# A change to a kernel

A Trainium2 kernel in raw Bass. Each change is traced through the code before it is run; then its result is given, and at the end why.

## The inputs

From the reference program:

~~~python
kernel_name = 'mk_adaln_d1_jaxref_r4_19d30b'
~~~

The reference program's inputs, by name, type and shape:

~~~text
L0_attn_x: float32 [1, 4096, 256]
L0_attn_W_attn: float32 [256, 768]
L0_attn_W_proj: float32 [256, 256]
L0_ffn_W: float32 [256, 256]
L0_ffn_b: float32 [256]
L0_ffn_lora_down: float32 [4, 100]
L0_ffn_lora_up: float32 [50, 4]
L0_ffn_down_aux: float32 [100, 256]
L0_ffn_up_aux: float32 [256, 50]
L0_c: float32 [1, 256]
L0_wmod: float32 [256, 1536]
~~~

## The kernel

This version passes the check below. Parts that the changes do not touch are left out, as marked.

~~~python
import concourse.bass as bass
from concourse import mybir
from contextlib import ExitStack
def kernel_body(nc, x, w_attn, w_proj, ffn_wT, ffn_b, lora_downT, lora_upT, down_aux, up_auxT,
                            cond_cols, w_mod, ident_in, causal_in, decay_rows, decay_cols, out):
    fp32 = mybir.dt.float32
    bf16 = mybir.dt.bfloat16
    ALU = mybir.AluOpType
    ACT = mybir.ActivationFunctionType
    AX_X = mybir.AxisListType.X
    P = 128
    T, C = x.shape
    CH = C // P
    NT = T // P
    NH, HD = 16, 16
    PARTS = 3
    PAIRS = [(0, 0), (0, 1), (0, 2), (1, 0), (1, 1), (2, 0)]
    SROWS = len(PAIRS) * HD
    G = 4
    GT = G * P
    NG = NT // G
    EPS = 1e-5
    BANK = 512
    CW = 2 * BANK
    RING = 3
    WIN = 5
    VR = 8
    SCORE_SCALE = -0.25
    def chunks(i):
        return -(-(i + 1) * P // CW)
    def chunk_keys(i, c):
        n = (i + 1) * P
        return max(0, n - CW * (c + 1)), n - CW * c
    def blocks(i):
        return min(WIN, i + 1)
    def jobs(i):
        nb = blocks(i)
        return [(0, min(3, nb))] + ([(3, nb)] if nb > 3 else [])
    NCMAX = chunks(NT - 1)
    first_multi = min(i for i in range(NT) if chunks(i) > 1)
    chunk_base = [0]
    for i in range(NT):
        chunk_base.append(chunk_base[-1] + NH * chunks(i))
    BY_ACT = [False, True, False]
    def count_units(i, q, s, kind):
        sel = [r for r in range(3) if BY_ACT[r] == kind]
        return q * len(sel) + sum(1 for r in sel if r < s)
    PER_TILE = {k: count_units(0, NH // 3, NH % 3, k) for k in (False, True)}
    unit_base = {k: [i * PER_TILE[k] for i in range(NT + 1)] for k in (False, True)}
    jobs_base = {k: [0] for k in (False, True)}
    alljobs_base = [0]
    for i in range(NT):
        for k in (False, True):
            jobs_base[k].append(jobs_base[k][-1] + len(jobs(i)) * PER_TILE[k])
        alljobs_base.append(alljobs_base[-1] + len(jobs(i)) * NH)
    class Unit:
        def __init__(self, i, q, s):
            self.i, self.q, self.s = i, q, s
            self.h = q * 3 + s
            self.nc = chunks(i)
            self.buf = (i * NH + s) % RING
            self.by_act = BY_ACT[s]
            self.jobs = jobs(i)
        def chunk(self, c):
            return self.h * self.nc + (chunk_base[self.i] + c)
        def units(self):
            return self.h + self.i * NH
        def kind_units(self):
            return count_units(self.i, self.q, self.s, self.by_act) + unit_base[self.by_act][self.i]
        def evacs(self, kind):
            return count_units(self.i, self.q, self.s, kind) * len(self.jobs) + jobs_base[kind][self.i]
        def slot(self):
            return (self.s - 1) % 3
        def groups_before_reuse(self):
            if isinstance(self.h, int) and self.h < 2:
                return self.i * GROUPS
            return self.q + (self.i * GROUPS + 1 + (self.s - 1) // 3)
        def all_jobs(self):
            return self.h * len(self.jobs) + alljobs_base[self.i]
        def back(self, lag):
            if isinstance(self.q, int):
                h = self.h - lag
                i = self.i
                if h < 0:
                    h, i = h + NH, i - 1
                return Unit(i, h // 3, h % 3) if i >= 0 else None
            s = self.s - lag
            return Unit(self.i, self.q + s // 3, s % 3)
    PEEL = 4
    def tile_units(eng, i, body):
        for h in range(PEEL):
            body(Unit(i, h // 3, h % 3), h)
        with eng.Fori(0, (NH - PEEL) // 3) as k:
            for r in range(3):
                s = PEEL + r
                body(Unit(i, k + s // 3, s % 3), None)
    TLAG = 2
    GROUPS = 1 + (NH - 1) // 3
    def paired(eng, n, body):
        for g in (0, 1):
            body(g, g, 0, g, n - 1 - g)
        with eng.Fori(1, n // 2 - 1) as k:
            for b in range(2):
                body(k * 2 + b, b, k, 2, 2)
        for g in (n - 2, n - 1):
            body(g, g % 2, g // 2, 2, n - 1 - g)
    parts_d = nc.dram_tensor("parts_d", [PARTS, 2, C, T], bf16, kind="Internal").ap()
    v_d = nc.dram_tensor("v_d", [T, C], fp32, kind="Internal").ap()
    y_d = nc.dram_tensor("y_d", [T, C], fp32, kind="Internal").ap()
    x_tiles = x.rearrange("(t p) c -> p t c", p=P)
# ... lines 111 to 114 left out
    with ctx:
        def sb(name, shape, dt, scope=ctx):
            return scope.enter_context(nc.sbuf_tensor(name, shape, dt))
        def sem(name):
            return ctx.enter_context(nc.semaphore(name))
        k_stack = sb("k_stack", [SROWS, NH, T], bf16)
        ident = sb("ident", [P, P], fp32)
        ident_b = sb("ident_b", [P, P], bf16)
        causal = sb("causal", [P, P], bf16)
# ... lines 124 to 153 left out
        with s1:
# ... lines 155 to 187 left out
            pt_ps = s1.enter_context(nc.psum_tensor("pt_ps", [P, CH, GT], fp32))
            kq_ps = s1.enter_context(nc.psum_tensor("kq_ps", [P, 4, GT], fp32))
            v_ps = s1.enter_context(nc.psum_tensor("v_ps", [P, G, C], fp32))
            w_ps = kq_ps
            KQ_OFF = [C, C + P, 0, P]
            SHIFT_A, SCALE_A, SHIFT_B, SCALE_B = range(4)
            MOD_OF = [0, 1, 3, 4]
            wa_d = w_attn.rearrange("(h p) n -> p h n", p=P)
            PE_MOD, PE_BIAS, PE_A2, PE_A3, PE_LW, PE_FB = range(1, 7)
            V_EPS, V_SIL, V_SH, V_BIAS, V_A2, V_A3, V_WF, V_DONE = 2, 7, 13, 22, 27, 28, 30, 36
            block = s1.enter_context(nc.Block())
            @block.sync
            def _(sp):
                for dst, src in ((cnd[:], cond_cols), (wmod_t, w_mod.rearrange("(h p) n -> p h n", p=P)),
                                 (wa, wa_d), (ident[:], ident_in)):
                    sp.dma_start(dst, src).then_inc(w_loaded, 16)
                def load_x(g, b):
                    sp.dma_start(xs[:, b], x_tiles[:, bass.ds(g * G, G), :]).then_inc(x_loaded[b], 16)
                load_x(0, 0)
                load_x(1, 1)
                for dst, src in ((wp_g[:], w_proj.rearrange("(h p) n -> p h n", p=P)),
                                 (wf_g[:], ffn_wT.rearrange("(h p) n -> p h n", p=P)),
                                 (ld_t[:], lora_downT), (lu_t[:], lora_upT), (da_t[:], down_aux),
                                 (ua_t[:], up_auxT), (b_row[:], ffn_b), (causal[:], causal_in)):
                    sp.dma_start(dst, src).then_inc(aux_loaded, 16)
                def body(g, b, k, first, last):
                    tok = bass.ds(g * GT, GT)
                    if last >= 2:
                        sp.wait_ge(xn_ready, g + 1)
                        load_x(g + 2, b)
                    for n, ready in ((0, high_ready), (None, v_out), (1, mid_ready), (2, low_ready)):
                        sp.wait_ge(ready, g + 1)
                        if n is None:
                            sp.dma_start(v_tiles[:, bass.ds(g * G, G), :], v_sb).then_inc(v_stored[b], 16)
                            continue
                        for kq in range(2):
                            sp.dma_start(parts_d[n, kq].rearrange("(m p) t -> p m t", p=P)[:, :, tok],
                                         part[n][:, 2 * kq:2 * kq + 2, :]).then_inc(parts_stored[b], 16)
                    sp.wait_ge(parts_stored[b], (k + 1) * 96)
                    for j, (_, kp) in enumerate(PAIRS):
                        sp.dma_start(k_stack[HD * j:HD * (j + 1), :, tok],
                                     parts_d[kp, 0, :, tok].rearrange("(h d) t -> d h t", d=HD)).then_inc(k_loaded, 16)
                for g in range(NG):
                    body(g, g % 2, g // 2, min(g, 2), min(NG - 1 - g, 2))
                sp.wait_ge(k_loaded, 16 * len(PAIRS) * NG)
                for b in range(2):
                    sp.wait_ge(v_stored[b], 16 * (NG // 2))
            @block.scalar
            def _(act):
                act.wait_ge(w_loaded, 64)
                nc.scalar.activation(tmp_c[:], cnd[:], ACT.Exp, scale=-1.0).then_inc(a_step, 1)
                act.wait_ge(v_step, V_EPS)
                def std(g, b):
                    act.wait_ge(stats_ready, g + 1)
                    nc.scalar.activation(sd[:, b, :], mv[:, b, :, 1], ACT.Sqrt, bias=eps_t[:, 0:1]).then_inc(std_ready, 1)
                def half_hT(g, b):
                    act.wait_ge(xnT_ready, g + 1)
                    nc.scalar.copy(hT[b][:, 0, :], pt_ps[:, 0, :]).then_inc(hT_by_act, 1)
                std(0, 0)
                act.wait_ge(v_step, V_BIAS)
                half_hT(0, 0)
                std(1, 1)
                def body(g, b, k, first, last):
                    if first >= 2:
                        act.wait_ge(low_ready, g - 1)
                    elif first == 0:
                        act.wait_ge(v_step, V_DONE)
                    for m in range(4):
                        act.wait_ge(kq_ready, g * 4 + (m + 1))
                        nc.scalar.activation(kq32[:, b, m, :], kq_ps[:, m, :], ACT.Identity, bias=kq_bias[:, m:m + 1]
                                             ).then_inc(kq_out, 1)
                    if last >= 1:
                        if first >= 1:
                            act.wait_ge(v_ready, g)
                        half_hT(g + 1, 1 - b)
                    if first >= 1:
                        act.wait_ge(parts_stored[1 - b], (k + b) * 96)
                    act.wait_ge(kq_out, g * 4 + 4)
                    nc.scalar.copy(part[0][:], kq32[:, b]).then_inc(high_ready, 1)
                    if last >= 2:
                        std(g + 2, b)
                    act.wait_ge(rest1_ready, g + 1)
                    nc.scalar.copy(part[1][:], kq32[:, b]).then_inc(mid_ready, 1)
                paired(act, NG, body)
            @block.gpsimd
            def _(pool):
                def body(g, b, k, first, last):
                    pool.wait_ge(mid_ready, g + 1)
                    nc.gpsimd.tensor_tensor(part[2][:], kq32[:, b], part[1][:], ALU.subtract).then_inc(low_ready, 1)
                paired(pool, NG, body)
            steps = [0]
            @block.vector
            def _(dve):
                def step(ins):
                    steps[0] += 1
                    ins.then_inc(v_step, 1)
                    return steps[0]
                def serial(ins):
                    dve.wait_ge(v_step, step(ins))
# ... lines 287 to 293 left out
                for cc in range(CH):
                    n = step(nc.vector.tensor_scalar(sil_bc[:, cc, :], ones_t[:], sil[:, cc:cc + 1], None, ALU.mult))
                assert n == V_SIL
                dve.wait_ge(pe_step, PE_MOD)
                serial(nc.vector.tensor_copy(mod_c[:], w_ps[:, 2, 0:8].rearrange("p (v h) -> p v h", h=CH)))
                g2 = gates[:].rearrange("p a c -> p (a c)")
                s2 = gsign.rearrange("p a c -> p (a c)")
                serial(nc.vector.tensor_copy(g2, w_ps[:, 0, :]))
                for a, v in ((0, SHIFT_A), (1, SHIFT_B)):
                    for cc in range(CH):
                        n = step(nc.vector.tensor_scalar(sh_bc[:, a, cc, :], ones_t[:], mod_c[:, v, cc:cc + 1], None, ALU.mult))
                assert n == V_SH
                for v in (SCALE_A, SCALE_B):
                    serial(nc.vector.tensor_scalar_add(mod_c[:, v, :], mod_c[:, v, :], 1.0))
                dve.wait_ge(pe_step, PE_BIAS)
                for cc in range(CH):
                    step(nc.vector.tensor_scalar(wa_f[:, cc, 0:C], wa[:, cc, 0:C], mod_c[:, SCALE_A, cc:cc + 1],
                                                 SCORE_SCALE, ALU.mult, ALU.mult))
                    step(nc.vector.tensor_scalar(wa_f[:, cc, C:3 * C], wa[:, cc, C:3 * C],
                                                 mod_c[:, SCALE_A, cc:cc + 1], None, ALU.mult))
                step(nc.vector.tensor_copy(kq_bias[:, 0:2], w_ps[:, 2, 0:2]))
                step(nc.vector.tensor_scalar(kq_bias[:, 2:4], w_ps[:, 2, 2:4], SCORE_SCALE, None, ALU.mult))
                serial(nc.vector.tensor_copy(v_bias[:], w_ps[:, 1, 0:C]))
                assert steps[0] == V_BIAS
                serial(nc.vector.tensor_scalar(s2, g2, 0.0, 2.0, ALU.is_ge, ALU.mult))
                serial(nc.vector.tensor_scalar_add(s2, s2, -1.0))
                serial(nc.vector.tensor_tensor(g2, g2, s2, ALU.mult))
                serial(nc.vector.scalar_tensor_tensor(g2, g2, 0.25, s2, ALU.max, ALU.mult))
                dve.wait_ge(pe_step, PE_A2)
                assert step(nc.vector.tensor_copy(a2_t[:], w_ps[0:4, 3, 0:C])) == V_A2
# ... lines 324 to 335 left out
                step(nc.vector.tensor_tensor(f_bias[:], w_ps[:, 0, 0:C], gates[:, 1, :], ALU.mult))
                serial(nc.vector.tensor_copy(ident_b[:], ident[:]))
                assert steps[0] == V_DONE
                def stats(g, b, k):
                    dve.wait_ge(x_loaded[b], (k + 1) * 16)
                    for t in range(G):
                        last = nc.vector.bn_stats(st6[:, b, t, :], xs[:, b, t, :])
                    last.then_inc(stat6_done, 1)
                def means(g, b):
                    for t in range(G):
                        last = nc.vector.bn_aggr(mv[:, b, t, :], st6[:, b, t, :])
                    last.then_inc(stats_ready, 1)
                def normalise(g, b):
                    dve.wait_ge(std_ready, g + 1)
                    nc.vector.reciprocal(rsd[:, b, :], sd[:, b, :]).then_inc(rstd_done, 1)
                    dve.wait_ge(rstd_done, g + 1)
                    for t in range(G):
                        last = nc.vector.tensor_scalar(xn[:, t, :], xs[:, b, t, :], mv[:, b, t, 0:1],
                                                       rsd[:, b, t:t + 1], ALU.subtract, ALU.mult)
                    last.then_inc(xn_ready, 1)
                def half_hT(g, b):
                    dve.wait_ge(xnT_ready, g + 1)
                    nc.vector.tensor_copy(hT[b][:, 1, :], pt_ps[:, 1, :]).then_inc(hT_by_dve, 1)
# ... lines 359 to 367 left out
                def body(g, b, k, first, last):
                    if last >= 1:
                        dve.wait_ge(xnT_ready, g + 1)
                        dve.wait_ge(stats_ready, g + 2)
                        normalise(g + 1, 1 - b)
                    if last >= 2:
                        stats(g + 2, b, k + 1)
                    if last >= 1:
                        if first >= 1:
                            dve.wait_ge(v_ready, g)
                        if last >= 2:
                            dve.wait_ge(stat6_done, g + 3)
                        half_hT(g + 1, 1 - b)
                    if last >= 2:
                        means(g + 2, b)
                    dve.wait_ge(high_ready, g + 1)
                    nc.vector.tensor_tensor(kq32[:, b], kq32[:, b], part[0][:], ALU.subtract).then_inc(rest1_ready, 1)
                    dve.wait_ge(v_ready, g + 1)
                    if first >= 1:
                        dve.wait_ge(v_stored[1 - b], (k + b) * 16)
                    nc.vector.tensor_tensor(v_sb, v_ps[:], v_bias[:].unsqueeze(1).to_broadcast([P, G, C]),
                                            ALU.add).then_inc(v_out, 1)
                paired(dve, NG, body)
            @block.tensor
            def _(pe):
                pe.wait_ge(w_loaded, 64)
                pe.wait_ge(v_step, V_SIL)
                for a, v in ((0, 2), (1, 5)):
                    for cc in range(CH):
                        nc.tensor.matmul(w_ps[:, 0, C * a:C * (a + 1)], sil_bc[:, cc, :], wmod_t[:, cc, C * v:C * (v + 1)],
                                         start=(cc == 0), stop=(cc == CH - 1))
                for a, v in enumerate(MOD_OF):
                    for hf in range(CH):
                        for cc in range(CH):
                            last = nc.tensor.matmul(w_ps[:, 2, 2 * a + hf:2 * a + hf + 1],
                                                    wmod_t[:, cc, C * v + P * hf:C * v + P * (hf + 1)],
                                                    sil[:, cc:cc + 1], start=(cc == 0), stop=(cc == CH - 1))
                last.then_inc(pe_step, 1)
                pe.wait_ge(v_step, V_SH)
                for m in range(4):
                    for cc in range(CH):
                        nc.tensor.matmul(w_ps[:, 2, m:m + 1], wa[:, cc, KQ_OFF[m]:KQ_OFF[m] + P],
                                         mod_c[:, SHIFT_A, cc:cc + 1], start=(cc == 0), stop=(cc == CH - 1))
                for cc in range(CH):
                    last = nc.tensor.matmul(w_ps[:, 1, 0:C], sh_bc[:, 0, cc, :], wa[:, cc, 2 * C:3 * C],
                                            start=(cc == 0), stop=(cc == CH - 1))
                last.then_inc(pe_step, 1)
                pe.wait_ge(aux_loaded, 128)
                nc.tensor.matmul(w_ps[0:4, 3, 0:C], ld_t[:], da_t[:], start=True, stop=True).then_inc(pe_step, 1)
                pe.wait_ge(v_step, V_A2)
                nc.tensor.matmul(w_ps[0:50, 3, 0:C], lu_t[:], a2_t[:], start=True, stop=True).then_inc(pe_step, 1)
                pe.wait_ge(v_step, V_A3)
                for cc in range(CH):
                    last = nc.tensor.matmul(w_ps[:, 3, C * cc:C * (cc + 1)], a3_t[:, P * cc:P * (cc + 1)], ua_t[:],
                                            start=True, stop=True)
                last.then_inc(pe_step, 1)
                pe.wait_ge(v_step, V_WF)
                for cc in range(CH):
                    nc.tensor.matmul(w_ps[:, 0, 0:C], sh_bc[:, 1, cc, :], wf_g[:, cc, :], start=(cc == 0), stop=False)
                nc.tensor.matmul(w_ps[:, 0, 0:C], ones_t[0:1, :], b_row[:], start=False, stop=True).then_inc(pe_step, 1)
                pe.wait_ge(v_step, V_DONE)
                def transposes(g):
                    pe.wait_ge(xn_ready, g + 1)
                    for t in range(G):
                        for cc in range(CH):
                            last = nc.tensor.transpose(pt_ps[:, cc, P * t:P * (t + 1)], xn[:, t, P * cc:P * (cc + 1)], ident[:])
                    last.then_inc(xnT_ready, 1)
                transposes(0)
                def body(g, b, k, first, last):
                    pe.wait_ge(hT_by_act, g + 1)
                    pe.wait_ge(hT_by_dve, g + 1)
                    for m in range(4):
                        if first >= 1:
                            pe.wait_ge(kq_out, g * 4 + (m - 3))
                        for cc in range(CH):
                            mm = nc.tensor.matmul(kq_ps[:, m, :], wa_f[:, cc, KQ_OFF[m]:KQ_OFF[m] + P], hT[b][:, cc, :],
                                                  start=(cc == 0), stop=(cc == CH - 1))
                        mm.then_inc(kq_ready, 1)
                    if last >= 1:
                        transposes(g + 1)
                    if first >= 1:
                        pe.wait_ge(v_out, g)
                    for t in range(G):
                        for cc in range(CH):
                            mm = nc.tensor.matmul(v_ps[:, t, :], hT[b][:, cc, P * t:P * (t + 1)], wa_f[:, cc, 2 * C:3 * C],
                                                  start=(cc == 0), stop=(cc == CH - 1))
                    mm.then_inc(v_ready, 1)
# ... lines 455 to 462 left out
        job_ready = sem("job_ready")
        job_out = {False: sem("job_out_dve"), True: sem("job_out_act")}
        staged = sem("staged")
        group_done = sem("group_done")
        group_out = sem("group_out")
        back_ready = sem("back_ready")
        spread_ready = sem("spread_ready")
        weight_ready = sem("weight_ready")
        y_out = sem("y_out")
        y_stored = [sem(f"y_stored{b}") for b in range(2)]
        t_step = sem("t_step")
        zeroed = sem("zeroed")
        s2 = ExitStack()
        with s2:
            q_stack = sb("q_stack", [SROWS, 2, NH, 2 * P], bf16, s2)
            probs = sb("probs", [P, RING, CW], fp32, s2)
            probsT = sb("probsT", [P, RING, WIN, P], fp32, s2)
            vals = sb("vals", [P, VR, C], fp32, s2)
            dec_r = sb("dec_r", [P, WIN * P], fp32, s2)
            dec_c = sb("dec_c", [P, WIN, P], fp32, s2)
            TC = 32
            vstage0 = sb("vstage0", [P, WIN, 1, TC], fp32, s2)
            vstage = sb("vstage", [P, WIN, 3, TC], fp32, s2)
            yT_sb = sb("yT_sb", [3 * TC, GROUPS, P], fp32, s2)
            y_sb = sb("y_sb", [P, 2, C], fp32, s2)
            negmax = sb("negmax", [P, 2, NH, NCMAX], fp32, s2)
            sums = sb("sums", [P, 2, NH, NCMAX], fp32, s2)
            negtop = sb("negtop", [P, NH], fp32, s2)
            spread = sb("spread", [P, NH, NCMAX], fp32, s2)
            weight = sb("weight", [P, NH, NCMAX], fp32, s2)
            scaled = sb("scaled", [P, NH, NCMAX], fp32, s2)
            total = sb("total", [P, NH], fp32, s2)
            factor = sb("factor", [P, NH], fp32, s2)
            s_ps = s2.enter_context(nc.psum_tensor("s_ps", [P, RING, CW], fp32))
            t_ps = s2.enter_context(nc.psum_tensor("t_ps", [P, BANK], fp32))
            g_ps = s2.enter_context(nc.psum_tensor("g_ps", [P, BANK], fp32))
            block = s2.enter_context(nc.Block())
            @block.sync
            def _(sp):
                sp.dma_start(dec_r[:], decay_rows).then_inc(decay_loaded, 16)
                sp.dma_start(dec_c[:], decay_cols).then_inc(decay_loaded, 16)
                def store_y(i):
                    sp.wait_ge(y_out, i + 1)
                    sp.dma_start(y_tiles[:, i, :], y_sb[:, i % 2, :]).then_inc(y_stored[i % 2], 16)
                for m in range(NT // 2):
                    if m >= 2:
                        sp.wait_ge(chunk_ready, chunk_base[2 * m - 2])
                    for j, (qp, _) in enumerate(PAIRS):
                        sp.dma_start(q_stack[HD * j:HD * (j + 1), m % 2, :, :],
                                     parts_d[qp, 1, :, 2 * P * m:2 * P * (m + 1)].rearrange("(h d) t -> d h t", d=HD)
                                     ).then_inc(q_loaded[m % 2], 16)
                    if m >= VR // 2:
                        sp.wait_ge(staged, GROUPS * (2 * m - VR + WIN + 1))
                    sp.dma_start(vals[:, (2 * m) % VR:(2 * m) % VR + 2, :], v_tiles[:, 2 * m:2 * m + 2, :]
                                 ).then_inc(vals_loaded[m % 2], 16)
                    for i in (2 * m - 4, 2 * m - 3):
                        if i >= 0:
                            store_y(i)
                for i in range(NT - 4, NT):
                    store_y(i)
                for b in range(2):
                    sp.wait_ge(y_stored[b], 16 * (NT // 2))
            def score_chunk(pe, u, c):
                k0, k1 = chunk_keys(u.i, c)
                b = (chunk_base[u.i] + c + u.s * u.nc) % RING
                need = u.chunk(c) - (RING - 1)
                if not isinstance(need, int) or need > 0:
                    pe.wait_ge(exp_done, need)
                q = q_stack[:, (u.i // 2) % 2, u.h, P * (u.i % 2):P * (u.i % 2 + 1)]
                for o in range(0, k1 - k0, BANK):
                    n = min(BANK, k1 - k0 - o)
                    diag = c == 0 and k0 + o + n == k1
                    last = nc.tensor.matmul(s_ps[:, b, o:o + n], q, k_stack[:, u.h, k0 + o:k0 + o + n],
                                            start=True, stop=not diag)
                    if diag:
                        last = nc.tensor.matmul(s_ps[:, b, o + n - P:o + n], ident_b[:], causal[:], start=False, stop=True)
                last.then_inc(chunk_ready, 1)
            def transpose_job(pe, u, j):
                if j == 0:
                    if u.by_act:
                        pe.wait_ge(decayed, u.kind_units() + 1)
                    else:
                        pe.wait_ge(exp_done, u.chunk(0) + 1)
                prev = u if j > 0 else u.back(1)
                if prev is not None:
                    pe.wait_ge(job_out[prev.by_act], prev.evacs(prev.by_act) + (j if j > 0 else len(prev.jobs)))
                if j == 0 and isinstance(u.h, int) and u.h == 1 and u.i > 0:
                    pe.wait_ge(y_out, u.i)
                w0 = min(CW, (u.i + 1) * P)
                b0, b1 = u.jobs[j]
                for b in range(b0, b1):
                    lo = w0 - P * (blocks(u.i) - b)
                    last = nc.tensor.transpose(t_ps[:, P * (b - b0):P * (b - b0 + 1)], probs[:, u.buf, lo:lo + P], ident[:])
                last.then_inc(job_ready, 1)
            def group_heads(u):
                return [u] if isinstance(u.h, int) and u.h == 0 else [u.back(2), u.back(1), u]
            def values_group(pe, u):
                n = u.q + u.i * GROUPS
                after = Unit(u.i, u.q, u.s + 1)
                for kind in (False, True):
                    pe.wait_ge(job_out[kind], after.evacs(kind))
                pe.wait_ge(staged, n + 1)
                if not (isinstance(n, int) and n == 0):
                    pe.wait_ge(group_out, n)
                heads = group_heads(u)
                vs = vstage0 if len(heads) == 1 else vstage
                nb = blocks(u.i)
                for b in range(nb):
                    for j, v in enumerate(heads):
                        last = nc.tensor.matmul(g_ps[TC * j:TC * (j + 1), 0:P], vs[:, b, j, :],
                                                probsT[:, v.slot(), b, :], start=(b == 0), stop=(b == nb - 1))
                last.then_inc(group_done, 1)
            def turn_back(pe, i):
                last_t = Unit(i + 1, 0, 0) if i + 1 < NT else Unit(i, (NH - 1) // 3, (NH - 1) % 3)
                k = last_t.by_act
                pe.wait_ge(job_out[k], last_t.evacs(k) + len(last_t.jobs))
                pe.wait_ge(group_out, GROUPS * (i + 1))
                for g in range(GROUPS):
                    w = TC if g == 0 else 3 * TC
                    o = 0 if g == 0 else TC + 3 * TC * (g - 1)
                    last = nc.tensor.transpose(t_ps[:, o:o + w], yT_sb[0:w, g, :], ident[0:w, 0:w])
                last.then_inc(back_ready, 1)
            @block.tensor
            def _(pe):
                def body(u, peeled):
                    t = u.back(TLAG)
                    if peeled == 0 and u.i % 2 == 0:
                        pe.wait_ge(q_loaded[(u.i // 2) % 2], 96 * (u.i // 4 + 1))
                    score_chunk(pe, u, 0)
                    if peeled is None and u.s == 0:
                        values_group(pe, u.back(3))
                    if peeled == 2 and u.i > 0:
                        values_group(pe, Unit(u.i - 1, (NH - 1) // 3, 0))
                    if peeled == 3:
                        if u.i > 0:
                            turn_back(pe, u.i - 1)
                        values_group(pe, Unit(u.i, 0, 0))
                    if t is not None:
                        transpose_job(pe, t, 0)
                    if u.nc > 1:
                        score_chunk(pe, u, 1)
                    if t is not None and len(t.jobs) > 1:
                        transpose_job(pe, t, 1)
                    for c in range(2, u.nc):
                        score_chunk(pe, u, c)
                for i in range(NT):
                    tile_units(pe, i, body)
                for h in (NH - 2, NH - 1):
                    for j in range(2):
                        transpose_job(pe, Unit(NT - 1, h // 3, h % 3), j)
                values_group(pe, Unit(NT - 1, (NH - 1) // 3, 0))
                turn_back(pe, NT - 1)
            def evacuate(eng, u, j, by_act):
                if u is None or u.by_act != by_act or j >= len(u.jobs):
                    return
                if j == 0:
                    need = u.groups_before_reuse()
                    if not isinstance(need, int) or need > 0:
                        eng.wait_ge(group_done, need)
                eng.wait_ge(job_ready, u.all_jobs() + j + 1)
                b0, b1 = u.jobs[j]
                dst = probsT[:, u.slot(), b0:b1, :]
                src = t_ps[:, 0:P * (b1 - b0)].rearrange("p (b q) -> p b q", q=P)
                if by_act:
                    ins = nc.scalar.copy(dst, src)
                else:
                    d0 = WIN - blocks(u.i) + b0
                    ins = nc.vector.tensor_tensor(dst, src, dec_c[:, d0:d0 + b1 - b0, :], ALU.mult)
                ins.then_inc(job_out[by_act], 1)
            @block.scalar
            def _(act):
                def exponential(u, c):
                    k0, k1 = chunk_keys(u.i, c)
                    b = (chunk_base[u.i] + c + u.s * u.nc) % RING
                    act.wait_ge(max_ready, u.chunk(c) + 1)
                    par = u.i % 2
                    src = s_ps[:, b, 0:k1 - k0]
                    dst = src
                    if c == 0:
                        old = u.back(RING)
                        if old is not None:
                            act.wait_ge(job_ready, old.all_jobs() + len(old.jobs))
                        dst = probs[:, u.buf, 0:k1 - k0]
                    nc.scalar.activation(dst, src, ACT.Exp, bias=negmax[:, par, u.h, c:c + 1], scale=-1.0,
                                         accum_out=sums[:, par, u.h, c:c + 1]).then_inc(exp_done, 1)
                def weights(i):
                    act.wait_ge(spread_ready, i + 1 - first_multi)
                    n = chunks(i)
                    nc.scalar.activation(weight[:, :, 0:n], spread[:, :, 0:n], ACT.Exp).then_inc(weight_ready, 1)
                def body(u, peeled):
                    t = u.back(TLAG)
                    exponential(u, 0)
                    evacuate(act, t, 0, True)
                    if u.nc > 1:
                        exponential(u, 1)
                    evacuate(act, t, 1, True)
                    for c in range(2, u.nc):
                        exponential(u, c)
                    if peeled == 0 and u.i > 0 and chunks(u.i - 1) > 1:
                        weights(u.i - 1)
                for i in range(NT):
                    tile_units(act, i, body)
                end = Unit(NT - 1, NH // 3, NH % 3)
                for lag in range(TLAG, 0, -1):
                    for j in range(2):
                        evacuate(act, end.back(lag), j, True)
                weights(NT - 1)
            @block.gpsimd
            def _(pool):
                nc.gpsimd.memset(vstage0[:], 0.0).then_inc(zeroed, 1)
                nc.gpsimd.memset(vstage[:], 0.0).then_inc(zeroed, 1)
                pool.wait_ge(zeroed, 2)
                pool.wait_ge(decay_loaded, 32)
                def decay(u):
                    w0 = min(CW, (u.i + 1) * P)
                    n = P * blocks(u.i)
                    pool.wait_ge(exp_done, u.chunk(0) + 1)
                    p = probs[:, u.buf, w0 - n:w0]
                    nc.gpsimd.tensor_tensor(p, p, dec_r[:, WIN * P - n:], ALU.mult).then_inc(decayed, 1)
                def stage(i, q, heads):
                    nb = blocks(i)
                    kt = i + 1 - nb
                    vs, h = (vstage0, 0) if heads == 1 else (vstage, q * 3 + 1)
                    done = 0
                    while done < nb:
                        r = (kt + done) % VR
                        n = min(nb - done, VR - r)
                        src = vals[:, r:r + n, bass.ds(h * HD, heads * HD)].rearrange("p b (j d) -> p b j d", d=HD)
                        last = nc.gpsimd.tensor_copy(vs[:, done:done + n, :, 0:HD], src)
                        done += n
                    last.then_inc(staged, 1)
                def last_group(i):
                    pool.wait_ge(group_done, GROUPS * i + GROUPS - 1)
                    stage(i, GROUPS - 2, 3)
                def body(u, peeled):
                    if peeled == 0 and u.i > 0:
                        last_group(u.i - 1)
                    if peeled == 1:
                        if u.i % 2 == 0:
                            pool.wait_ge(vals_loaded[(u.i // 2) % 2], 16 * (u.i // 4 + 1))
                        stage(u.i, 0, 1)
                    if peeled is None and u.s == 1:
                        k = u.q - 1
                        pool.wait_ge(group_done, k + (GROUPS * u.i + 1))
                        stage(u.i, k, 3)
                    if u.by_act:
                        decay(u)
                for i in range(NT):
                    tile_units(pool, i, body)
                last_group(NT - 1)
            tsteps = [0]
            @block.vector
            def _(dve):
                dve.wait_ge(decay_loaded, 32)
                def serial(ins):
                    tsteps[0] += 1
                    ins.then_inc(t_step, 1)
                    dve.wait_ge(t_step, tsteps[0])
                def maximum(u, c):
                    k0, k1 = chunk_keys(u.i, c)
                    b = (chunk_base[u.i] + c + u.s * u.nc) % RING
                    dve.wait_ge(chunk_ready, u.chunk(c) + 1)
                    nc.vector.tensor_reduce(out=negmax[:, u.i % 2, u.h, c:c + 1], in_=s_ps[:, b, 0:k1 - k0],
                                            axis=AX_X, op=ALU.min).then_inc(max_ready, 1)
                def spreads(i):
                    n = chunks(i)
                    dve.wait_ge(max_ready, chunk_base[i + 1])
                    if i > first_multi:
                        dve.wait_ge(weight_ready, i - first_multi)
                    serial(nc.vector.tensor_reduce(out=negtop[:], in_=negmax[:, i % 2, :, 0:n], axis=AX_X, op=ALU.min))
                    nc.vector.tensor_tensor(spread[:, :, 0:n], negtop[:].unsqueeze(2).to_broadcast([P, NH, n]),
                                            negmax[:, i % 2, :, 0:n], ALU.subtract).then_inc(spread_ready, 1)
                def factors(i):
                    n = chunks(i)
                    dve.wait_ge(exp_done, chunk_base[i + 1])
                    if n == 1:
                        serial(nc.vector.reciprocal(factor[:], sums[:, i % 2, :, 0]))
                        return
                    dve.wait_ge(weight_ready, i + 1 - first_multi)
                    serial(nc.vector.tensor_tensor(scaled[:, :, 0:n], weight[:, :, 0:n], sums[:, i % 2, :, 0:n], ALU.mult))
                    serial(nc.vector.reduce_sum(total[:], scaled[:, :, 0:n], axis=AX_X))
                    serial(nc.vector.reciprocal(total[:], total[:]))
                    serial(nc.vector.tensor_tensor(factor[:], total[:], weight[:, :, 0], ALU.mult))
                def finish(i):
                    dve.wait_ge(back_ready, i + 1)
                    if i >= 2:
                        dve.wait_ge(y_stored[i % 2], 16 * (i // 2))
                    nc.vector.tensor_tensor(y_sb[:, i % 2, :].rearrange("p (h d) -> p h d", d=HD),
                                            t_ps[:].rearrange("p (h w) -> p h w", w=TC)[:, :, 0:HD],
                                            factor[:].unsqueeze(2).to_broadcast([P, NH, HD]), ALU.mult).then_inc(y_out, 1)
                def group_to_sb(u):
                    n = u.q + u.i * GROUPS
                    dve.wait_ge(group_done, n + 1)
                    if u.i > 0 and isinstance(u.h, int) and u.h == 0:
                        dve.wait_ge(back_ready, u.i)
                    w = TC * len(group_heads(u))
                    nc.vector.tensor_copy(yT_sb[0:w, u.q, :], g_ps[0:w, 0:P]).then_inc(group_out, 1)
                def body(u, peeled):
                    t = u.back(TLAG)
                    maximum(u, 0)
                    if peeled == 3 and u.i > 0:
                        finish(u.i - 1)
                    evacuate(dve, t, 0, False)
                    if u.nc > 1:
                        maximum(u, 1)
                    evacuate(dve, t, 1, False)
                    for c in range(2, u.nc):
                        maximum(u, c)
                    if u.i > 0:
                        if peeled == 0 and chunks(u.i - 1) > 1:
                            spreads(u.i - 1)
                        if peeled == 1:
                            factors(u.i - 1)
                        if peeled == 2:
                            group_to_sb(Unit(u.i - 1, (NH - 1) // 3, 0))
                    if peeled == 3:
                        group_to_sb(Unit(u.i, 0, 0))
                    if peeled is None and u.s == 0:
                        group_to_sb(u.back(3))
                for i in range(NT):
                    tile_units(dve, i, body)
                end = Unit(NT - 1, NH // 3, NH % 3)
                for lag in range(TLAG, 0, -1):
                    for j in range(2):
                        evacuate(dve, end.back(lag), j, False)
                group_to_sb(Unit(NT - 1, (NH - 1) // 3, 0))
                spreads(NT - 1)
                factors(NT - 1)
                finish(NT - 1)
        B3 = 2
        NB = NT // B3
        xy_loaded = [sem(f"xy_loaded{b}") for b in range(2)]
        yT_ready = sem("yT_ready")
        yT_out = sem("yT_out")
        att_ready = sem("att_ready")
        x2_done = sem("x2_done")
        var_ready = sem("var_ready")
        dev_ready = sem("dev_ready")
        n_ready = sem("n_ready")
        nT_ready = sem("nT_ready")
        nT_out = sem("nT_out")
        ff_ready = sem("ff_ready")
        biased = sem("biased")
        o_ready = sem("o_ready")
        o_stored = [sem(f"o_stored{b}") for b in range(2)]
        r_step = sem("r_step")
        s3 = ExitStack()
        with s3:
            x_sb = sb("x_sb", [P, 2, B3, C], fp32, s3)
            yy = sb("yy", [P, 2, B3, C], fp32, s3)
            yT = sb("yT", [P, 2, B3, CH, P], fp32, s3)
# ... lines 814 to 822 left out
            yT_ps = s3.enter_context(nc.psum_tensor("yT_ps", [P, 2, B3, CH, P], fp32))
            at_ps = s3.enter_context(nc.psum_tensor("at_ps", [P, 2, B3, C], fp32))
            nT_ps = s3.enter_context(nc.psum_tensor("nT_ps", [P, 2, B3, CH, P], fp32))
            ff_ps = s3.enter_context(nc.psum_tensor("ff_ps", [P, 2, B3, C], fp32))
            block = s3.enter_context(nc.Block())
            @block.sync
            def _(sp):
                def load(m):
                    sp.dma_start(yy[:, m % 2], y_tiles[:, B3 * m:B3 * (m + 1), :]).then_inc(xy_loaded[m % 2], 16)
                    sp.dma_start(x_sb[:, m % 2], x_tiles[:, B3 * m:B3 * (m + 1), :]).then_inc(xy_loaded[m % 2], 16)
                load(0)
                load(1)
                for m in range(NB):
                    if m + 2 < NB:
                        sp.wait_ge(x2_done, m + 1)
                        load(m + 2)
                    sp.wait_ge(o_ready, m + 1)
                    sp.dma_start(out_tiles[:, B3 * m:B3 * (m + 1), :], o_sb[:, m % 2]).then_inc(o_stored[m % 2], 16)
                for b in range(2):
                    sp.wait_ge(o_stored[b], 16 * (NB // 2))
            @block.tensor
            def _(pe):
                def half_a(m):
                    b = m % 2
                    pe.wait_ge(xy_loaded[b], 32 * (m // 2 + 1))
                    if m >= 2:
                        pe.wait_ge(yT_out, m - 1)
                    for t in range(B3):
                        for cc in range(CH):
                            last = nc.tensor.transpose(yT_ps[:, b, t, cc, :], yy[:, b, t, P * cc:P * (cc + 1)], ident[:])
                    last.then_inc(yT_ready, 1)
                    pe.wait_ge(yT_out, m + 1)
                    if m >= 2:
                        pe.wait_ge(x2_done, m - 1)
                    for t in range(B3):
                        for cc in range(CH):
                            last = nc.tensor.matmul(at_ps[:, b, t, :], yT[:, b, t, cc, :], wp_g[:, cc, :],
                                                    start=(cc == 0), stop=(cc == CH - 1))
                    last.then_inc(att_ready, 1)
                def half_b(m):
                    b = m % 2
                    pe.wait_ge(n_ready, m + 1)
                    if m >= 2:
                        pe.wait_ge(nT_out, m - 1)
                    for t in range(B3):
                        for cc in range(CH):
                            last = nc.tensor.transpose(nT_ps[:, b, t, cc, :], nrm[:, b, t, P * cc:P * (cc + 1)], ident[:])
                    last.then_inc(nT_ready, 1)
                    pe.wait_ge(nT_out, m + 1)
                    if m >= 2:
                        pe.wait_ge(o_ready, m - 1)
                    for t in range(B3):
                        for cc in range(CH):
                            last = nc.tensor.matmul(ff_ps[:, b, t, :], nT[:, b, t, cc, :], wf_g[:, cc, :],
                                                    start=(cc == 0), stop=(cc == CH - 1))
                    last.then_inc(ff_ready, 1)
                half_a(0)
                for m in range(NB):
                    if m + 1 < NB:
                        half_a(m + 1)
                    half_b(m)
            @block.scalar
            def _(act):
                def half_a(m):
                    b = m % 2
                    act.wait_ge(yT_ready, m + 1)
                    if m >= 2:
                        act.wait_ge(att_ready, m - 1)
                    nc.scalar.copy(yT[:, b], yT_ps[:, b]).then_inc(yT_out, 1)
                    act.wait_ge(var_ready, m + 1)
                    if m >= 2:
                        act.wait_ge(n_ready, m - 1)
                    nc.scalar.activation(sd3[:, b, :], mv3[:, b, :, 1], ACT.Sqrt, bias=eps_t[:, 0:1]).then_inc(dev_ready, 1)
                def half_b(m):
                    b = m % 2
                    act.wait_ge(nT_ready, m + 1)
                    if m >= 2:
                        act.wait_ge(ff_ready, m - 1)
                    nc.scalar.copy(nT[:, b], nT_ps[:, b]).then_inc(nT_out, 1)
                half_a(0)
                for m in range(NB):
                    if m + 1 < NB:
                        half_a(m + 1)
                    half_b(m)
            @block.gpsimd
            def _(pool):
                for m in range(NB):
                    b = m % 2
                    pool.wait_ge(x2_done, m + 1)
                    if m >= 2:
                        pool.wait_ge(o_ready, m - 1)
                    nc.gpsimd.tensor_tensor(x2b[:, b], x2[:, b], f_bias[:].unsqueeze(1).to_broadcast([P, B3, C]),
                                            ALU.add).then_inc(biased, 1)
            rsteps = [0]
            @block.vector
            def _(dve):
                def serial(ins):
                    rsteps[0] += 1
                    ins.then_inc(r_step, 1)
                    dve.wait_ge(r_step, rsteps[0])
                def half_a(m):
                    b = m % 2
                    dve.wait_ge(att_ready, m + 1)
                    dve.wait_ge(xy_loaded[b], 32 * (m // 2 + 1))
                    if m >= 2:
                        dve.wait_ge(biased, m - 1)
                    nc.vector.tensor_tensor(x2[:, b], x_sb[:, b], at_ps[:, b], ALU.add).then_inc(x2_done, 1)
                    dve.wait_ge(x2_done, m + 1)
                    for t in range(B3):
                        last = nc.vector.bn_stats(q6[:, t, :], x2[:, b, t, :])
                    serial(last)
                    for t in range(B3):
                        last = nc.vector.bn_aggr(mv3[:, b, t, :], q6[:, t, :])
                    last.then_inc(var_ready, 1)
                def half_a2(m):
                    b = m % 2
                    dve.wait_ge(dev_ready, m + 1)
                    serial(nc.vector.reciprocal(rs3[:, b, :], sd3[:, b, :]))
                    if m >= 2:
                        dve.wait_ge(nT_ready, m - 1)
                    dve.wait_ge(var_ready, m + 1)
                    for t in range(B3):
                        last = nc.vector.tensor_scalar(nrm[:, b, t, :], x2[:, b, t, :], mv3[:, b, t, 0:1], rs3[:, b, t:t + 1],
                                                       ALU.subtract, ALU.mult)
                    last.then_inc(n_ready, 1)
                def half_b(m):
                    b = m % 2
                    dve.wait_ge(ff_ready, m + 1)
                    dve.wait_ge(biased, m + 1)
                    if m >= 2:
                        dve.wait_ge(o_stored[b], 16 * (m // 2))
                    nc.vector.tensor_tensor(o_sb[:, b], ff_ps[:, b], x2b[:, b], ALU.add).then_inc(o_ready, 1)
                half_a(0)
                half_a2(0)
                for m in range(NB):
                    if m + 1 < NB:
                        half_a(m + 1)
                        half_a2(m + 1)
                    half_b(m)
def kernel(**inputs):
# ... lines 963 to 966 left out
    def a(name):
        return _np.asarray(inputs[name])
    P, WIN, LENGTH, ECHOIC = 128, 5, 512, 16
    ramp = _np.linspace(0.0, 1.0, LENGTH - ECHOIC + 1).astype(_np.float32)
    decay = 1.0 - _np.power(ramp, _np.float32(1.0 / _np.e))
    decay = _np.concatenate([_np.ones(ECHOIC - 1), decay]).astype(_np.float32)
    dist = _np.arange(P)[:, None] + P * (WIN - 1) - _np.arange(P * WIN)[None, :]
    rows = _np.where((dist >= 0) & (dist < LENGTH), decay[_np.clip(dist, 0, LENGTH - 1)], 0).astype(_np.float32)
    cols = rows.reshape(P, WIN, P).transpose(2, 1, 0)
    bf16 = _mybir.dt.np(_mybir.dt.bfloat16)
    causal = _np.where(_np.arange(P)[None, :] > _np.arange(P)[:, None], 1e30, 0.0).astype(bf16)
    ins = {
        "x": a("L0_attn_x")[0],
        "w_attn": a("L0_attn_W_attn"), "w_proj": a("L0_attn_W_proj"),
        "ffn_wT": a("L0_ffn_W").T, "ffn_b": a("L0_ffn_b")[None, :],
        "lora_downT": a("L0_ffn_lora_down").T, "lora_upT": a("L0_ffn_lora_up").T,
        "down_aux": a("L0_ffn_down_aux"), "up_auxT": a("L0_ffn_up_aux").T,
# ... lines 984 to 988 left out
    for name, v in ins.items():
        v = _np.ascontiguousarray(v)
        arrays[f"{name}_dram"] = v
        args.append(nc.dram_tensor(f"{name}_dram", v.shape, _mybir.dt.from_np(v.dtype), kind="ExternalInput").ap())
    out = nc.dram_tensor("out_dram", ins["x"].shape, _mybir.dt.float32, kind="ExternalOutput").ap()
    kernel_body(nc, *args, out)
    r = _run(nc, [arrays], core_ids=[0])
    return r.results[0]["out_dram"][None]
~~~

## The check

Each version is built for the chip and then run in the instruction-level simulator with its race detector on. The run must end, and the outputs must be finite and agree with the reference within bounds. A version can fail by a data race, a semaphore race, a deadlock, NaN or inf, wrong values, a read of memory that it has not written, or a refusal by the build. The simulator fills memory that was never written with NaN and refuses most reads of bytes that still belong to an earlier tile. The race detector takes semaphore waits and drains, with what follows from them, as order. Queue order serves between TensorE's matmuls and transposes, except in the row-tile case below; on another engine it does not order a compute instruction's write after an earlier compute instruction's read, whatever the distance. It also counts as data races, when nothing orders them, two engines on one PSUM bank and 32-partition quadrant, reads included; two matmuls from different row tiles of one tiling mode into one bank and quadrant; and two Pool instructions in which different Q7 cores both read or both write the same 16 partitions, the cores being counted from each operand's start partition. A wait on an engine's compute instruction covers its earlier compute instructions. Most reads of SBUF or PSUM bytes last written under another tensor's name are refused, padding included.

## Change 1, to the kernel above

~~~diff
--- before.py
+++ after.py
@@ -75,6 +75,10 @@
             if isinstance(self.h, int) and self.h < 2:
                 return self.i * GROUPS
             return self.q + (self.i * GROUPS + 1 + (self.s - 1) // 3)
+        def groups_issued(self):
+            if isinstance(self.h, int) and self.h < 2:
+                return self.i * GROUPS + self.h
+            return self.q + (self.i * GROUPS + (self.s + 2) // 3)
         def all_jobs(self):
             return self.h * len(self.jobs) + alljobs_base[self.i]
         def back(self, lag):
@@ -494,8 +498,8 @@
             total = sb("total", [P, NH], fp32, s2)
             factor = sb("factor", [P, NH], fp32, s2)
             s_ps = s2.enter_context(nc.psum_tensor("s_ps", [P, RING, CW], fp32))
-            t_ps = s2.enter_context(nc.psum_tensor("t_ps", [P, BANK], fp32))
-            g_ps = s2.enter_context(nc.psum_tensor("g_ps", [P, BANK], fp32))
+            t_ps = s2.enter_context(nc.psum_tensor("t_ps", [P, 2, BANK], fp32))
+            g_ps = t_ps[:, 1, :]
             block = s2.enter_context(nc.Block())
             @block.sync
             def _(sp):
@@ -543,16 +547,18 @@
                         pe.wait_ge(decayed, u.kind_units() + 1)
                     else:
                         pe.wait_ge(exp_done, u.chunk(0) + 1)
-                prev = u if j > 0 else u.back(1)
-                if prev is not None:
-                    pe.wait_ge(job_out[prev.by_act], prev.evacs(prev.by_act) + (j if j > 0 else len(prev.jobs)))
+                prev = u.back(1)
+                if prev is not None and j < len(prev.jobs):
+                    pe.wait_ge(job_out[prev.by_act], prev.evacs(prev.by_act) + j + 1)
                 if j == 0 and isinstance(u.h, int) and u.h == 1 and u.i > 0:
                     pe.wait_ge(y_out, u.i)
+                if j == 1:
+                    pe.wait_ge(group_out, u.groups_issued())
                 w0 = min(CW, (u.i + 1) * P)
                 b0, b1 = u.jobs[j]
                 for b in range(b0, b1):
                     lo = w0 - P * (blocks(u.i) - b)
-                    last = nc.tensor.transpose(t_ps[:, P * (b - b0):P * (b - b0 + 1)], probs[:, u.buf, lo:lo + P], ident[:])
+                    last = nc.tensor.transpose(t_ps[:, j, P * (b - b0):P * (b - b0 + 1)], probs[:, u.buf, lo:lo + P], ident[:])
                 last.then_inc(job_ready, 1)
             def group_heads(u):
                 return [u] if isinstance(u.h, int) and u.h == 0 else [u.back(2), u.back(1), u]
@@ -575,12 +581,12 @@
             def turn_back(pe, i):
                 last_t = Unit(i + 1, 0, 0) if i + 1 < NT else Unit(i, (NH - 1) // 3, (NH - 1) % 3)
                 k = last_t.by_act
-                pe.wait_ge(job_out[k], last_t.evacs(k) + len(last_t.jobs))
+                pe.wait_ge(job_out[k], last_t.evacs(k) + 1)
                 pe.wait_ge(group_out, GROUPS * (i + 1))
                 for g in range(GROUPS):
                     w = TC if g == 0 else 3 * TC
                     o = 0 if g == 0 else TC + 3 * TC * (g - 1)
-                    last = nc.tensor.transpose(t_ps[:, o:o + w], yT_sb[0:w, g, :], ident[0:w, 0:w])
+                    last = nc.tensor.transpose(t_ps[:, 0, o:o + w], yT_sb[0:w, g, :], ident[0:w, 0:w])
                 last.then_inc(back_ready, 1)
             @block.tensor
             def _(pe):
@@ -622,7 +628,7 @@
                 eng.wait_ge(job_ready, u.all_jobs() + j + 1)
                 b0, b1 = u.jobs[j]
                 dst = probsT[:, u.slot(), b0:b1, :]
-                src = t_ps[:, 0:P * (b1 - b0)].rearrange("p (b q) -> p b q", q=P)
+                src = t_ps[:, j, 0:P * (b1 - b0)].rearrange("p (b q) -> p b q", q=P)
                 if by_act:
                     ins = nc.scalar.copy(dst, src)
                 else:
@@ -748,7 +754,7 @@
                     if i >= 2:
                         dve.wait_ge(y_stored[i % 2], 16 * (i // 2))
                     nc.vector.tensor_tensor(y_sb[:, i % 2, :].rearrange("p (h d) -> p h d", d=HD),
-                                            t_ps[:].rearrange("p (h w) -> p h w", w=TC)[:, :, 0:HD],
+                                            t_ps[:, 0, :].rearrange("p (h w) -> p h w", w=TC)[:, :, 0:HD],
                                             factor[:].unsqueeze(2).to_broadcast([P, NH, HD]), ALU.mult).then_inc(y_out, 1)
                 def group_to_sb(u):
                     n = u.q + u.i * GROUPS
~~~

### Trace

1. Hunks in order.
 - `groups_issued` is a new count of value groups, per unit.
 - `t_ps` becomes `[P, 2, BANK]` and `g_ps` becomes `t_ps[:, 1, :]`; the PSUM tensor `g_ps` goes away.
 - `transpose_job`: the wait moves from the last job issued to the same `j` of the previous unit. A wait on `group_out` is added for `j == 1`, and the output goes to `t_ps[:, j, ...]`.
 - `turn_back`: waits for `last_t.evacs(k) + 1` instead of all its jobs, and writes plane 0.
 - `evacuate` reads plane `j`; `finish` reads plane 0. `group_to_sb` is not altered.

2. Space and legality. `s_ps` is 3 x 1024 x 4 B = 12 KiB, six banks. `t_ps` is 2 x 512 x 4 B = 4 KiB, two banks. The total is eight banks, as before. Each plane is exactly 2 KiB, so job 0 and the turn back own bank 0, while job 1 and the groups own bank 1. Each matmul output stays inside one bank: job 0 covers at most 3 x 128 columns, job 1 at most 2 x 128. `g_ps[TC * j:..., 0:P]` slices an access pattern in two dimensions, which is well formed.

3. Bank 0: can a job 0 transpose meet the previous unit's evacuation? `prev.evacs(prev.by_act) + j + 1` with j = 0 counts everything that engine did before `prev`, plus its job 0. Each `job_out` semaphore has one incrementing engine, in queue order. Older units were covered by the same wait one unit earlier. This closes.

4. Bank 0 with `turn_back(i - 1)`, issued at `peeled == 3`. The last unit transposed is h = 0 of tile i, which is `Unit(i + 1, 0, 0)` in the function's own index. Its job 0 evacuation is awaited by `+ 1`. The next job 0, for h = 1, waits for `y_out >= u.i`, so `finish` has read plane 0. For the final tile, `last_t` is h = 15, whose job 0 is covered. Closed.

5. Bank 1: can `values_group` write while an older job 1 is being read? `after.evacs(kind)` for both kinds counts every job of all units up to the group's last head. At u.h = 6 the group has heads 1, 2, 3 and transposes have been issued through h = 3. At u.h = 2 it is the previous tile's last group, with transposes issued through h = 15. At u.h = 3 it is group 0, with transposes through h = 0. All issued job 1s are therefore evacuated, and `group_out >= n` covers the older group.

6. Bank 1 the other way: does `groups_issued` equal the groups TensorE has issued before each job 1? GROUPS = 6.
 - h = 0 (at u.h = 2): i*6, the previous tile's last group included.
 - h = 1 (at u.h = 3): i*6 + 1, group 0 included.
 - h = 2: q = 0, s = 2 gives 0 + (4 // 3) = 1. h = 3: q = 1, s = 0 gives 1 + 0 = 1.
 - h = 4 (at u.h = 6): 1 + 3 // 3 = 2, with group 1 just issued.
 - h = 14 and 15: 4 + 1 = 5 and 5 + 0 = 5, with groups 0 to 4 issued.
 The counts are exact, so bank 1 has no unordered pair here. They also require the copy of a group issued in the very same body, which raises the question of where VectorE performs that copy.

7. First trips: `jobs(i)` has one entry for i = 0, 1, 2, with nb = 1, 2, 3. So `if t is not None and len(t.jobs) > 1` never calls job 1 there, and the new wait does not execute. The first two-job tile is i = 3, where nb = 4 gives `[(0, 3), (3, 4)]`. Tile 3 exists, because `first_multi` needs a tile with more than 1024 keys, so NT is at least 9.

8. Tile 3, u.h = 2 (`peeled == 2`), t = h 0 of tile 3. TensorE's order is: `score_chunk(pe, u, 0)`; `values_group(pe, Unit(2, 5, 0))`, with n = 5 + 12 = 17; `transpose_job(pe, t, 0)`; then `transpose_job(pe, t, 1)`. The last waits `group_out >= groups_issued() = 18`. The 18th increment is the copy of group n = 17.

9. VectorE in the same body runs `maximum(u, 0)`, `evacuate(dve, t, 0, False)`, `evacuate(dve, t, 1, False)`, and only later `if peeled == 2: group_to_sb(Unit(u.i - 1, (NH - 1) // 3, 0))`. Unit t has s = 0 and `BY_ACT[0]` is False, so VectorE, not ScalarE, evacuates it. Its j = 1 call executes `eng.wait_ge(job_ready, u.all_jobs() + j + 1)`.
 Here `alljobs_base[3]` = 3 x 16 = 48 and h = 0, so it waits for `job_ready >= 50`. TensorE's job 0 of this unit brings 49; job 1 brings 50.

10. Could anything else supply either value? `group_out` is incremented only in `group_to_sb` on VectorE. The copy for n = 17 stands behind the wait for 50 in VectorE's instruction stream. `job_ready` is incremented only by `transpose_job` on TensorE, and the 50th stands behind the wait for 18. The Trainium skill's architecture overview gives each engine its own instruction stream, with semaphores the only link between engines, and its PSUM page makes VectorE's queue strict FIFO. Neither wait can be bypassed: `group_out` stays at 17 and `job_ready` at 49. The cycle closes.

11. Is it reached on every schedule? Before it, tiles 0 to 2 use plane 0 for jobs and plane 1 for groups, with the waits of steps 3 to 5; nothing there is left unordered. `group_done` for n = 17 needs staging by `last_group(2)` on Pool, issued at tile 3's h = 0 body, so that group itself completes. Only its copy is stuck.

12. Remaining places. At u.s = 0 or `peeled == 3`, t has s = 1 and ScalarE evacuates it, so that cycle is absent with up to two chunks. With three or more chunks, `maximum(u, 2)` precedes `group_to_sb` on VectorE, while `score_chunk(pe, u, 2)` follows job 1 on TensorE: a second cycle, if T exceeds 2048. The first cycle does not depend on T.

13. Weighing: bank ordering is sound, but the added wait asks for a copy that VectorE issues only after evacuating the job behind that wait. The stop at tile 3, head 0, job 1 is certain and is met before any other fault. The forecast is a deadlock.

Verdict before the run: it deadlocks (chance of passing: 2 in 100).

### Result

The version deadlocked.

~~~text
DeadlockException: Deadlock detected!
simulate(): machine quiescent with 14 timeline(s) still parked — deadlock:
  Core 0: DVE waits for PE, PE waits for DVE.
  The program has branches, so an instruction said to be still to come may never run.
  Core 0: DVE is stuck at I-19838 (TensorTensor, kernel.py:636): job_ready (Sem137) is 49 and must be >= 50. PE I-1654 (Matmult, kernel.py:561) would add 1, but PE is stuck at it; 404 more instructions would add to it.
  Core 0: PE is stuck at I-1654 (Matmult, kernel.py:561): group_out (Sem142) is 17 and must be >= 18. DVE I-19840 (TensorCopy, kernel.py:765) would add 1, but comes 1 instruction after I-19838, where DVE is stuck; 87 more instructions would add to it.
  Core 0: ACT is stuck at I-12803 (EventSemaphore, just before kernel.py:652): max_ready (Sem134) is 51 and must be >= 52. DVE I-19842 (TensorReduce, kernel
~~~

## Trying a fix

Steps 8 to 10 found this cycle: DVE holds at `job_ready` 49, needing 50, before the TensorCopy that would raise `group_out` from 17 to 18 for PE. Every same-body `group_to_sb` must precede job 1's evacuation; that also removes step 12's `maximum(u, 2)` cycle.

~~~diff
--- before.py
+++ after.py
@@ -772,4 +772,10 @@
                     if u.nc > 1:
                         maximum(u, 1)
+                    if peeled == 2 and u.i > 0:
+                        group_to_sb(Unit(u.i - 1, (NH - 1) // 3, 0))
+                    if peeled == 3:
+                        group_to_sb(Unit(u.i, 0, 0))
+                    if peeled is None and u.s == 0:
+                        group_to_sb(u.back(3))
                     evacuate(dve, t, 1, False)
                     for c in range(2, u.nc):
@@ -780,10 +786,4 @@
                         if peeled == 1:
                             factors(u.i - 1)
-                        if peeled == 2:
-                            group_to_sb(Unit(u.i - 1, (NH - 1) // 3, 0))
-                    if peeled == 3:
-                        group_to_sb(Unit(u.i, 0, 0))
-                    if peeled is None and u.s == 0:
-                        group_to_sb(u.back(3))
                 for i in range(NT):
                     tile_units(dve, i, body)
~~~

TensorE issues the group before job 0, chunk 1 and job 1; VectorE now copies it after `maximum(u, 1)` and before job 1's evacuation. The group needs evacuations and copies from earlier bodies and earlier staging, so the earlier wait should close no cycle. `finish` still precedes group 0's copy. Counts and memory are unchanged. The remaining risk is a bank or buffer race in later tiles that the stop at tile 3 hid; the recounted waits make that unlikely. Chance of passing: 90 in 100.

The patched version passed the check.

The pass confirms that no cycle is left, including in the later tiles; the patched version was not run on a chip. It cures the fault. Job 1 still cannot overlap the group's copy. "Every same-body `group_to_sb` must precede job 1's evacuation" holds only at `peeled == 2`. In the other two cases ScalarE evacuates `t`, so the copy need only precede `maximum(u, 2)`; those moves were not tested alone.

## Why change 1 failed

A wait may only ask for an increment that does not itself need the guarded instruction, whether through a queue's order or through another wait. The rule comes from the code's waits and the Trainium skill's PSUM page, which makes VectorE's queue strict FIFO.

Before the change the copy stood in the same place, but `g_ps` was a tensor of its own and job 1 waited on `job_out` alone. A chip would hang as well: the debugging page lists an unsatisfiable set of semaphore waits as a cause of hangs.

The trace in hindsight. The forecast was right, by the real cause. Steps 8 to 10 decided it, and they hold on recount.

Step 12 left T open. The message settles it: 87 further `group_out` instructions after the pending one, with 8 before it, make 96 = 3*NT, so NT = 32 and T = 4096; 404 for `job_ready` gives the same. Tiles from 16 on therefore have three or more chunks, and the second cycle named there is real, though the run stopped before it. The patched version does not have it, since the copy now precedes `maximum(u, c)` for c from 2. Its pass also supports the bank orderings of steps 3 to 6, in the simulator only.

To carry over. When two uses are put in one PSUM bank and a wait for the other use's copy-out is added, check where the copying engine issues that copy: anything before it in that engine's queue that waits for the guarded instruction, or for one that cannot run until the guarded one has issued, makes a cycle.
